# A change to a kernel

A Trainium2 kernel in raw Bass. Each change is traced through the code before it is run; then its result is given, and at the end why.

## The inputs

From the reference program:

~~~python
kernel_name = 'mk_gps_d1_gnn_r8_08c565'
~~~

The reference program's inputs, by name, type and shape:

~~~text
x: float32 [6250, 256]
src: int32 [100000]
dst: int32 [100000]
edge_attr_64: float32 [100000, 64]
node_vec1: float32 [6250, 1]
L0_gnn_W_self: float32 [256, 256]
L0_gnn_W_func: float32 [256, 256]
L0_gnn_W_att: float32 [1, 576]
L0_mix_Wq: float32 [256, 256]
L0_mix_bq: float32 [256]
L0_mix_Wk: float32 [256, 256]
L0_mix_bk: float32 [256]
L0_mix_Wv: float32 [256, 256]
L0_mix_bv: float32 [256]
L0_mix_Wo: float32 [256, 256]
L0_mix_bo: float32 [256]
L0_mix_W1: float32 [256, 1024]
L0_mix_b1: float32 [1024]
L0_mix_W2: float32 [1024, 256]
L0_mix_b2: float32 [256]
L0_mix_ln1_g: float32 [256]
L0_mix_ln1_b: float32 [256]
L0_mix_ln2_g: float32 [256]
L0_mix_ln2_b: float32 [256]
L0_ffn_router_w1: float32 [256, 128]
L0_ffn_router_b1: float32 [128]
L0_ffn_router_w2: float32 [128, 6]
L0_ffn_router_b2: float32 [6]
L0_ffn_expert_w1: float32 [6, 256, 256]
L0_ffn_expert_b1: float32 [6, 256]
L0_ffn_expert_w2: float32 [6, 256, 256]
L0_ffn_expert_b2: float32 [6, 256]
L0_ffn_expert_w3: float32 [6, 256, 256]
L0_ffn_expert_b3: float32 [6, 256]
~~~

## The kernel

This version passes the check below. Parts that the changes do not touch are left out, as marked.

~~~python
from contextlib import ExitStack
import concourse.bass as bass
from concourse import mybir
F32 = mybir.dt.float32
I32 = mybir.dt.int32
U32 = mybir.dt.uint32
BF16 = mybir.dt.bfloat16
F32R = mybir.dt.float32r
ALU = mybir.AluOpType
ACT = mybir.ActivationFunctionType
AX = mybir.AxisListType
N, D = 6250, 256
E, ED = 100000, 64
R = 125
GROUP = 2 * R
GROUPS = N // GROUP
BLOCKS = N // R
# ... lines 18 to 20 left out
QS, CS = 85, 10
# ... lines 22 to 33 left out
ORDER = {by: {w: n + 1 for n, w in enumerate(sorted(((k, what) for k in range(RUNS) for what in at),
                                                    key=lambda w: (RUN * w[0] + at[w[1]], first * w[0], list(at).index(w[1]))))}
# ... lines 36 to 44 left out
APART = 1e3
LEAST = -3e4
CHUNK = 32
SPLIT = 112
ATTRS = 3
# ... lines 50 to 62 stand in the diff
PB = 3
FOUT = [(GROUPS + FB - 1 - k) // FB for k in range(FB)]
TOUT = [(GROUPS + XB - 1 - k) // XB for k in range(XB)]
BIG = 1e30
EPS = 1e-5
# ... lines 68 to 71 left out
PACK = 9
# ... lines 73 to 75 left out
RANKS_IN = (6, 1, 1)
# ... lines 77 to 86 left out
    def did(self, ins):
        ins.then_inc(self.sem, 1)
        self.k += 1
# ... lines 90 to 93 left out
def freed(eng, sem, count):
    if not (isinstance(count, int) and count <= 0):
        eng.wait_ge(sem, count)
# ... lines 97 to 101 left out
def build(nc, x, src, dst, attr, wselfT, wfuncT, wfunc, att_nodes, att_edge, wq, wk, wv, wo, w1, w2,
# ... lines 103 to 105 left out
    with ctx:
        def sb(name, shape, dt=F32, stack=ctx):
            return stack.enter_context(nc.sbuf_tensor(name, shape, dt))
        sems = {}
        def s(name):
            if name not in sems:
                sems[name] = ctx.enter_context(nc.semaphore(name))
            return sems[name]
        xn_rows = nc.dram_tensor("xn_rows", (N, D), F32).ap()
# ... lines 115 to 127 left out
        def rows_of(t, g):
            v = t.rearrange("(g j p) d -> g p j d", j=2, p=R)
            return v[bass.ds(g, 1)].rearrange("g p j d -> (g p) j d")
        ident = sb("ident", [128, 128])
        bmask = sb("bmask", [128, 128])
# ... lines 133 to 166 left out
        spread = acc[0:BLOCKS, after_reset:after_reset + CS * QS // 2].bitcast(BF16)
# ... lines 168 to 175 left out
        p_phi = [acc[:, after_ew + (1 + k) * 2 * D:after_ew + (2 + k) * 2 * D].rearrange("p (j n) -> p j n", j=2)
                 for k in range(PB)]
        assert after_ew + (1 + PB) * 2 * D <= BLOCKS * (D + 1)
# ... lines 179 to 183 left out
        before = sb("before", [TABLES, 1])
        gates = sb("gates", [RUNS, TABLES + 2 + 3, RUN])
        spare = sb("spare", [128, 4 * 258])
        m_x, zrow = spare[0:R, 0:2 * D].rearrange("p (j n) -> p j n", j=2), spare[:, 2 * D:3 * D]
        p_v3 = sb("p_v3", [R, 2, 258])
        m_xr = p_v3[:].rearrange("p j n -> p (j n)")[:, 0:2 * D].rearrange("p (j n) -> p j n", j=2)
        work = sb("work", [128, 16 * 512])
        def w(k, shape, n=1):
            v = work[0:shape[0], 512 * k:512 * (k + n)]
            size = 1
            for a in shape[1:]:
                size *= a
            v = v[:, 0:size]
            if len(shape) == 3:
                v = v.rearrange("p (a b) -> p a b", a=shape[1])
            return v
        xn_in, xnT_in = w(0, [R, 2, D]), w(1, [128, 2, GROUP])
        f_self = w(1, [R, 2, D])
# ... lines 202 to 213 stand in the diff
        blocks_oh = w(14, [QS, CS, BLOCKS])
        m_q, m_e, m_r, m_n = w(2, [128, 2, GROUP]), w(3, [128, 2, GROUP]), w(4, [128, 2, GROUP]), w(5, [128, 2, GROUP])
        m_z, m_y, m_yb, m_yT = w(6, [R, 2, D]), w(7, [R, 2, D]), w(8, [R, 2, D]), w(9, [128, 2, GROUP])
        m_h = w(10, [128, FC, GROUP], 4)
# ... lines 218 to 271 left out
        kvbd = sb("kvbd", [128, 2, 128], stack=place)
        ksbd = sb("ksbd", [128, 2, 128], stack=place)
# ... lines 274 to 295 left out
        bank = [ctx.enter_context(nc.psum_tensor(f"bank{i}", [128, 512], F32)) for i in range(8)]
        def pt(b):
            return bank[b][:, 0:2 * GROUP].rearrange("p (c n) -> p c n", c=2)
        def pr_(b):
            return bank[b][0:R, :].rearrange("p (j n) -> p j n", j=2)
        def ph(b):
            return bank[b][:, :].rearrange("p (c n) -> p c n", c=2)
# ... lines 303 to 318 left out
        def scored(k, what):
# ... lines 320 to 322 left out
        chain = bank[2]
# ... lines 324 to 326 left out
        def _(sp):
            def load(sem, dst_, src_):
                sp.dma_start(dst_, src_).then_inc(s(sem), 16)
            def load_rows(sem, dst_, src_):
                for a, b in ((0, SPLIT), (SPLIT, R)):
                    sp.dma_start(dst_[a:b], src_[a:b]).then_inc(s(sem), 16)
            with nc.allow_non_contiguous_dma(reason="one index of each pair of edge tiles"):
# ... lines 334 to 336 left out
            def x_in(g):
                freed(sp, s("turned"), g - LN + 1)
                freed(sp, s(f"rows_out{g % LN}"), 32 * (g // LN))
                load_rows(f"group_in{g % LN}", n_x[g % LN], rows_of(x, g))
            attr_v = attr.rearrange("(p c k) f -> c p k f", p=R, k=CHUNK)
            def attr_in(c):
                freed(sp, s("attr_used"), c - ATTRS + 1)
                load_rows(f"third_in{c % ATTRS}", attr_s[:, c % ATTRS], attr_v[c])
# ... lines 345 to 352 left out
            load("w_in", wkv_s[:, :, 0:D], cols(wk))
            load("w_in", wkv_s[:, :, D:2 * D], cols(wv))
            x_in(2)
            attr_in(1)
            for g in range(3, LN):
# ... lines 358 to 368 left out
            def mix_weights(k):
                if k < 6:
                    load("w2_in", rv[:, k, :], rowvecs[k:k + 1, :].to_broadcast([R, D]))
                else:
                    to, src_ = ((wq_s[:], cols(wq)), (wo_s[:], cols(wo)), (w1_s[:], cols(w1)), (w2_s[:], cols(w2)),
                                (bv_bc[:], bkv[:, D:2 * D].to_broadcast([128, D])), (bq_c[:], bq), (b1_c[:], b1),
                                (rb2_bc[:], rb2.to_broadcast([R, EXPERTS])), (rb1_c[:], rb1), (eb_c[:, 0], eb1), (eb_c[:, 1], eb2),
                                (wself_s[:], cols(wselfT)), (rw1_s[:], cols(rw1)), (rw2_s[:], rw2))[k - 6]
                    load("w2_in", to, src_)
            def by_run(t):
                return t.rearrange("k (s z) -> s k z", z=RUN)
            for g in range(GROUPS):
                sp.wait_ge(s("normed"), g + 1)
                load_rows(f"rows_out{g % LN}", rows_of(xn_rows, g), n_x[g % LN])
                if g > 1:
                    columns_out(g - 2)
                    if g - 2 + LN < GROUPS:
                        x_in(g - 2 + LN)
# ... lines 387 to 404 left out
            def kv_in(g):
                k = g % LN
                if g < LN:
                    sp.wait_ge(s(f"rows_out{k}"), 32 * GIN[k])
# ... lines 409 to 416 stand in the diff
                    attr_in(c)
                if g < LOADS_MIX:
# ... lines 419 to 424 stand in the diff
            def relative_in(k):
                freed(sp, s("k_pe"), scored(k - 1, "s2"))
                load("rel_in", rel_oh[:, 0:RUN * R], rel_d[RUN * k:RUN * (k + 1)].rearrange("t e -> (t e)")[None, :].to_broadcast([128, RUN * R]))
            def run_in(k):
                h = k % 2
                freed(sp, s("k_dve"), scored(k - 2, "p"))
# ... lines 431 to 435 left out
            sp.wait_ge(s("v_ones"), 2 * PB + FB + 3)
# ... lines 437 to 439 left out
            for k in range(LN):
                sp.wait_ge(s(f"rows_out{k}"), 32 * GIN[k])
            sp.wait_ge(s("kv_done"), 1)
            def mix_in(g):
# ... lines 444 to 447 left out
                load_rows("m_xn", xn_in, rows_of(xn_rows, g))
            def self_out(g):
                sp.wait_ge(s("l_self"), g + 1)
                load_rows("self_out", rows_of(self_rows, g), l_self)
            def mix_out(g):
                sp.wait_ge(s("m_out"), g + 1)
                load_rows("m_stored", rows_of(mix_rows, g), m_o)
            def whole_in(g):
                freed(sp, s("m_out"), g)
                load_rows("m_whole", m_x, rows_of(x, g))
                load_rows("m_whole", m_xr, rows_of(xn_rows, g))
# ... lines 459 to 487 left out
            def group_in(g):
                freed(sp, s("c_t"), g - CBUF + 1)
                freed(sp, s("c_x1"), g - CBUF + 1)
                for to, rows in ((c_self, self_rows), (c_xn, xn_rows), (c_x2, mix_rows)):
                    load_rows(f"group_in{g % CBUF}", to[g % CBUF], rows_of(rows, g))
# ... lines 493 to 523 left out
            def block_out(b):
                sp.wait_ge(s("o_sum"), b + 1)
                load_rows(f"rows_out{4 + b % 2}", out[R * b:R * (b + 1)], o_out[b % 2])
# ... lines 527 to 538 left out
            for k in range(2):
                sp.wait_ge(s(f"rows_out{4 + k}"), 32 * (GIN[4 + k] + BLOCKS // 2))
        @block.gpsimd
        def _(pool):
# ... lines 543 to 553 left out
            pool.affine_select(out=ident[:], in_=ident[:], compare_op=ALU.not_equal, fill=1.0, base=0,
                               pattern=[[-1, 128]], channel_multiplier=1).then_inc(s("consts"), 1)
            bm = bmask[:].rearrange("p (b k) -> p b k", k=HEAD)
# ... lines 557 to 564 left out
            pool.memset(zeros, 0.0).then_inc(s("consts"), 1)
# ... lines 566 to 580 left out
            pool.wait_ge(s("a_done"), 4)
            pool.wait_ge(s("packed"), 1)
            for k in range(FB):
                pool.wait_ge(s(f"f_out{k}"), 32 * FOUT[k])
# ... lines 585 to 617 left out
        def _(pe):
            def mm(o, l, r, first, last_, **kw):
                return pe.matmul(o, l, r, start=first, stop=last_, **kw)
            pe.wait_ge(s("tab_v"), 1)
            pe.wait_ge(s("consts"), 4)
            for c in range(CS):
                for k in range(KEYS):
                    last = mm(bank[1][0:QS, c:c + 1], below[:, k, c::CS], ones_p[0:LISTS // KEYS, 0:1], k == 0, k == KEYS - 1)
            last.then_inc(s("tab_ps"), 1)
            pe.wait_ge(s("w_in"), 16 * LOADS_EARLY)
            for c in range(2):
                for o in range(2):
                    last = mm(bank[0][:, 2 * c:2 * c + 2], wfunc_s[:, o, c * 128:(c + 1) * 128],
# ... lines 631 to 636 left out
            def its_bank(kind, g, j):
                return bank[ROTATION[SLOT[kind, g, j] % len(ROTATION)]]
            def bank_read(kind, g, j):
                n = SLOT[kind, g, j] - len(ROTATION)
                if n >= 0:
                    was, g0, j0 = PRODUCTS[n]
                    pe.wait_ge(s(READ_BY[was]), g0 + 1 if was == "index" else 2 * g0 + j0 + 1)
            def transposes(g):
                pe.wait_ge(s("normed"), g + 1)
                freed(pe, s("columns"), g)
                for c in range(2):
                    for j in range(2):
                        last = pe.transpose(pt(2)[:, c, j * R:(j + 1) * R], n_x[g % LN][:, j, c * 128:(c + 1) * 128],
                                            ident[0:R, 0:R])
                last.then_inc(s("turned"), 1)
            def func(g, j):
                pe.wait_ge(s("columns"), g + 1)
                bank_read("func", g, j)
                for c in range(2):
                    last = mm(its_bank("func", g, j)[0:R, 0:D + 2], n_xT[g % XB][:, c, j * R:(j + 1) * R], wfuncT_s[:, c, :],
                              c == 0, c == 1)
                last.then_inc(s("func"), 1)
            def kv_part(g, j):
                pe.wait_ge(s(f"group_in{g % LN}"), 32 * GIN[g % LN] + 16 * (g // LN + 1))
# ... lines 661 to 676 stand in the diff
                bank_read("index", a, 0)
                for j in range(JH):
                    k = JH * (a % 2) + j
                    last = pe.transpose(its_bank("index", a, 0)[0:R, j * QS:(j + 1) * QS], (src_f, rel_l)[a // 2][:, k * R:(k + 1) * R],
# ... lines 681 to 687 stand in the diff
                if 0 <= i - 1 < GROUPS:
                    func(i - 1, 0)
                    func(i - 1, 1)
                if 8 <= i < 12:
                    index_columns(i - 8)
                if i == 0:
                    pe.wait_ge(s("tab_v"), 5)
                    for c in range(CS):
                        last = pe.transpose(its_bank("blocks", 0, c // JH)[0:BLOCKS, c % JH * QS:(c % JH + 1) * QS], blocks_oh[:, c, :],
                                            ident[0:QS, 0:QS])
                    last.then_inc(s("tab_ps"), 1)
            for i in range(GROUPS + 2):
                if i < GROUPS:
                    kv_part(i, 0)
                    kv_part(i, 1)
                if i == 1:
                    pe.wait_ge(s("scored"), 2 * GROUPS)
                    pe.transpose(bank[2][0:BLOCKS, 0:R], sc[:], ident[0:R, 0:R]).then_inc(s("look_ps"), 1)
# ... lines 706 to 713 stand in the diff
                for h in range(2):
                    bank_read("spread", k, h)
                    last = mm(its_bank("spread", k, h)[0:R, 0:JH * QS], s2_b[:, k, 0:R], spread[:, h * JH * QS:(h + 1) * JH * QS],
                              True, True)
            last.then_inc(s("look_ps"), 1)
            pe.wait_ge(s("a_done"), 4)
            pe.wait_ge(s("s2_spread"), 2 * PART)
            def queries(g):
                pe.wait_ge(s("m_xnT"), 16 * (g + 1))
                freed(pe, s("l_self"), g)
                for o in range(2):
                    for c in range(2):
                        last = mm(pt(0)[:, o, :], wq_s[:, c, o * 128:(o + 1) * 128], xnT_in[:, c, :], c == 0, c == 1)
                last.then_inc(s("m_q"), 1)
            def self_part(g):
                pe.wait_ge(s("m_qread"), 2 * (g + 1))
                pe.wait_ge(s("m_min"), 2 * (g + 1))
                for j in range(2):
                    for c in range(2):
                        last = mm(pr_(0)[:, j, :], xnT_in[:, c, j * R:(j + 1) * R], wself_s[:, c, :], c == 0, c == 1)
                last.then_inc(s("l_self_ps"), 1)
            def attention(g):
                pe.wait_ge(s("m_phi"), g + 1)
                freed(pe, s("m_yT"), g)
                for o in range(2):
                    last = mm(pt(1)[:, o, :], ksbd[:, o, :], m_n[:, o, :], True, True)
                last.then_inc(s("m_nd"), 1)
            def project(g):
                pe.wait_ge(s("m_att"), g + 1)
                for j in range(2):
                    for c in range(2):
                        last = mm(pr_(1)[:, j, :], m_e[:, c, j * R:(j + 1) * R], wo_s[:, c, :], c == 0, c == 1)
                last.then_inc(s("m_o_ps"), 1)
            def turn(g):
                pe.wait_ge(s("m_y"), g + 1)
                for c in range(2):
                    for j in range(2):
                        last = pe.transpose(pt(1)[:, c, j * R:(j + 1) * R], m_y[:, j, c * 128:(c + 1) * 128],
                                            ident[0:R, 0:R])
                last.then_inc(s("m_T"), 1)
            def hidden(g, f):
                pe.wait_ge(s("m_yT"), g + 1)
                freed(pe, s("m_hread"), g * 8 + f - 1)
                for c in range(2):
                    last = mm(bank[5 + f % 2][:, 0:GROUP], w1_s[:, c, f * 128:(f + 1) * 128], m_yT[:, c, :], c == 0, c == 1)
                last.then_inc(s("m_h"), 1)
            def down(g, j, h):
# ... lines 761 to 764 left out
                for f in range(h * FC // 2, (h + 1) * FC // 2):
                    last = mm(pr_(7)[:, j, :], m_h[:, f, j * R:(j + 1) * R], w2_s[:, f, :], f == 0, f == FC - 1)
                if h == 1:
                    last.then_inc(s("m_d"), 1)
            def look_up(k):
                pe.wait_ge(s("k_dve"), scored(k, "oh"))
                for z in range(RUN):
                    q, c = divmod(RUN * k + z, CS)
                    last = mm(k_look[:, PART * z:PART * (z + 1)], rel_oh[0:R, z * R:z * R + 128], s2_p[:, c * QS + q, :], True, True)
                last.then_inc(s("k_pe"), 1)
            def turn_scores(k):
                pe.wait_ge(s("k_dve"), scored(k, "u1"))
                pe.transpose(k_turn, k_u[:], ident[0:R, 0:R]).then_inc(s("k_pe"), 1)
            def ends(k):
                pe.wait_ge(s("k_dve"), scored(k, "sb"))
                mm(k_ends[:, 0:RUN], k_b[:, 0:1], ident[0:RUN, 0:RUN], True, True)
                mm(k_ends[:, RUN:2 * RUN], k_b[:, R - 1:R], ident[0:RUN, 0:RUN], True, True).then_inc(s("k_pe"), 1)
            def carried(k):
                pe.wait_ge(s("k_dve"), scored(k, "row"))
                mm(k_col, k_rows[0:1, 0, :], ones_row[:, 0:1], True, True)
                mm(k_moved, ones_row[:, 0:R], k_rows[0:1, 2, :], True, True).then_inc(s("k_pe"), 1)
            def turn_back(k):
                pe.wait_ge(s("k_dve"), scored(k, "p"))
                pe.transpose(k_far, k_e[:], ident[0:RUN, 0:RUN]).then_inc(s("k_pe"), 1)
# ... lines 789 to 793 left out
            def step(n):
# ... lines 795 to 797 left out
                mm(bank[3 + n % 2][0:R, 0:D + 1], onehot[:, n % AHEAD, :], ring[:, n % RING, 0:D + 1], True, True).then_inc(s("stepped"), 1)
# ... lines 799 to 804 left out
            def body(i, more=True):
# ... lines 806 to 831 left out
                if i + 1 < GROUPS:
                    down(i + 1, 1, 1)
                steps(i, 22, 30)
                if more:
# ... lines 836 to 853 stand in the diff
            for n in range(-LEAD, -ZS):
                scores(n)
            for i in range(-1, GROUPS):
                body(i, i < GROUPS - 2)
            def residual(g):
# ... lines 859 to 861 left out
                to = pr_(2 + 2 * (g % 2))
                mm(to, ident[0:R, 0:R], c_xn[k], True, False)
                pe.wait_ge(s("c_have"), 2 * g + 2)
                mm(to, ident[0:R, 0:R], c_self[k], False, True).then_inc(s("c_gnn"), 1)
            def norm_turn(g):
                pe.wait_ge(s("normed"), GROUPS + 2 * (g + 1))
                freed(pe, s("c_xT"), g)
                for c in range(2):
                    for j in range(2):
                        last = pe.transpose(pt(1)[:, c, j * R:(j + 1) * R],
                                            accv[:, 2 * g + j, c * 128:(c + 1) * 128], ident[0:R, 0:R])
                last.then_inc(s("c_T1"), 1)
            def router(g):
                pe.wait_ge(s("c_xT"), g + 1)
                freed(pe, s("c_lg"), g - 1)
                for c in range(2):
                    last = mm(bank[3 + 4 * (g % 2)][:, 0:GROUP], rw1_s[:, c, :], c_xT[g % 2][:, c, :], c == 0, c == 1)
                last.then_inc(s("c_rh_ps"), 1)
            def logits(g):
                pe.wait_ge(s("c_rh"), g + 1)
                for j in range(2):
                    last = mm(bank[3 + 4 * (g % 2)][0:R, 256 + 8 * j:256 + 8 * j + EXPERTS],
                              c_rh[g % 2][:, j * R:(j + 1) * R], rw2_s[:], True, True)
                last.then_inc(s("c_lg_ps"), 1)
            def ranks(p):
# ... lines 887 to 889 left out
                to = bank[RANKS_IN[p]]
                mm(to[0:R, 280:280 + n], tri, r_m[:, 0:n], True, False)
                mm(to[0:R, 280:280 + n], ones, r_cum[:, 0:n], False, True)
                mm(to[0:R, 272:272 + EXPERTS], ones, r_e[:, 0, :], True, True).then_inc(s("r_ps"), 1)
# ... lines 894 to 915 left out
            def tile_turn(k):
                pe.wait_ge(s(f"third_in{k % 3}"), 16 * (2 * AIN[k % 3] + k // 3 + 1))
                freed(pe, s("g_xT"), k)
                for c in range(2):
                    for j in range(JT):
                        last = pe.transpose(ph(0)[:, c, j * 128:(j + 1) * 128], g_x[k % 3][:, j, c * 128:(c + 1) * 128],
                                            ident[:])
                last.then_inc(s("g_T"), 1)
            def layer1(k):
# ... lines 925 to 927 left out
                for o in range(2):
                    for c in range(2):
                        last = mm(ph(2 + k % 2)[:, o, 0:T], g_w1[k % 2][:, c, o * 128:(o + 1) * 128],
                                  g_xT[k % 2][:, c, 0:T], c == 0, c == 1)
                last.then_inc(s("g_h1"), 1)
            def layer2(k):
# ... lines 934 to 936 left out
                for o in range(2):
                    for c in range(2):
                        last = mm(ph(4 + k % 2)[:, o, 0:T], g_w2[k % 2][:, c, o * 128:(o + 1) * 128],
                                  g_h1[k % 2][:, c, 0:T], c == 0, c == 1)
                last.then_inc(s("g_h2"), 1)
            def layer3(k):
# ... lines 943 to 945 left out
                for j in range(JT):
                    for c in range(2):
                        last = mm(ph(6 + k % 2)[:, j, :], g_h2[k % 2][:, c, j * 128:(j + 1) * 128],
# ... lines 949 to 967 left out
        def _(act):
# ... lines 969 to 981 left out
            def n_columns(g):
# ... lines 983 to 985 left out
                act.activation(n_xT[g % XB], pt(2), ACT.Copy).then_inc(s("columns"), 1)
            def func_copy(g, j):
                act.wait_ge(s("func"), 2 * g + j + 1)
                if j == 0:
                    freed(act, s(f"f_out{g % FB}"), 32 * (g // FB))
                of = bank[ROTATION[SLOT["func", g, j] % len(ROTATION)]]
                act.activation(f_s[g % FB][:, j, 0:D], of[0:R, 0:D], ACT.Copy).then_inc(s("f_done"), 1)
                act.activation(f_s[g % FB][:, j, D + 1:D + 2], of[0:R, D:D + 1], ACT.Copy).then_inc(s("f_done"), 1)
                act.activation(sc[:, 2 * g + j:2 * g + j + 1], of[0:R, D + 1:D + 2], ACT.Copy).then_inc(s("scored"), 1)
            def func_out(g):
                act.wait_ge(s("f_done"), 4 * g + 4)
                for a, b in ((0, SPLIT), (SPLIT, R)):
                    act.dma_start(rows_of(func_rows, g)[a:b], f_s[g % FB][a:b]).then_inc(s(f"f_out{g % FB}"), 16)
            def kv_parts(g, j):
                act.wait_ge(s("p1_kv"), 2 * g + j + 1)
# ... lines 1001 to 1009 stand in the diff
            for i in range(GROUPS + 3):
                if i < GROUPS:
                    n_rstd(i)
                if 0 <= i - 2 < GROUPS:
# ... lines 1014 to 1018 left out
                if i == 1:
                    act.wait_ge(s("tab_ps"), 3)
                    for h in range(2):
                        act.activation(spread[:, h * JH * QS:(h + 1) * JH * QS],
                                       bank[ROTATION[SLOT["blocks", 0, h]]][0:BLOCKS, 0:JH * QS], ACT.Copy).then_inc(s("spread"), 1)
            for g in range(GROUPS):
                for j in range(2):
                    kv_parts(g, j)
            act.wait_ge(s("look_ps"), 2)
            for k in range(PART):
                for h in range(2):
                    act.activation(s2_p[:, h * JH * QS:(h + 1) * JH * QS, k],
                                   bank[ROTATION[SLOT["spread", k, h] % len(ROTATION)]][0:R, 0:JH * QS],
                                   ACT.Copy).then_inc(s("s2_spread"), 1)
            def m_queries(g):
                act.wait_ge(s("m_min"), 2 * (g + 1))
                freed(act, s("m_o_ps"), g)
                act.activation(m_e, m_q, ACT.Exp).then_inc(s("m_exp"), 1)
                freed(act, s("m_phi"), g)
# ... lines 1038 to 1041 left out
            def m_turn(g):
                act.wait_ge(s("m_T"), g + 1)
                freed(act, s("m_h"), g * 8)
                act.activation(m_yT, pt(1), ACT.Copy).then_inc(s("m_yT"), 1)
            def m_hidden(g, f):
                act.wait_ge(s("m_h"), g * 8 + f + 1)
                freed(act, s("m_d"), 2 * g)
                act.activation(m_h[:, f], bank[5 + f % 2][:, 0:GROUP], ACT.Relu, bias=b1_c[:, f:f + 1]).then_inc(s("m_hread"), 1)
# ... lines 1050 to 1055 left out
            def shares(n):
                k, z = divmod(n, RUN)
                if z == 0:
                    act.wait_ge(s("k_dve"), scored(k, "ap"))
# ... lines 1060 to 1062 left out
            def rescale(k):
                act.wait_ge(s("k_dve"), scored(k, "cm"))
# ... lines 1065 to 1100 left out
            def self_copy(i):
                act.wait_ge(s("l_self_ps"), i + 1)
                freed(act, s("self_out"), 32 * i)
                act.activation(l_self, pr_(0), ACT.Copy).then_inc(s("l_self"), 1)
# ... lines 1105 to 1107 left out
            def clear(a, b):
                return act.activation(acc[:, a:b], zeros[0:R, 0:1].to_broadcast([R, b - a]), ACT.Copy).then_inc(s("cleared"), 1)
            m_norm(0)
            act.wait_ge(s("kv_done"), 1)
# ... lines 1112 to 1122 left out
            def have_self(g):
# ... lines 1124 to 1126 left out
                for j in range(2):
                    act.activation(c_self[k][:, j], c_self[k][:, j], ACT.Copy,
# ... lines 1129 to 1135 left out
            def norm_copy(g):
                act.wait_ge(s("c_T1"), g + 1)
                freed(act, s("c_rh_ps"), g - 1)
                act.activation(c_xT[g % 2], pt(1), ACT.Copy).then_inc(s("c_xT"), 1)
# ... lines 1140 to 1166 left out
            def turned(k):
                act.wait_ge(s("g_T"), k + 1)
                freed(act, s("g_h1"), k - 1)
                act.activation(g_xT[k % 2][:, :, 0:T], ph(0)[:, :, 0:T], ACT.Copy).then_inc(s("g_xT"), 1)
# ... lines 1171 to 1209 left out
        def _(v):
            t = Own(v, s("tab_own"), 0, 0)
            def p1_statistics(g):
                own = Own(v, s("p1a_own"), 2, g)
                v.wait_ge(s(f"group_in{g % LN}"), 32 * (g // LN + 1))
# ... lines 1215 to 1252 left out
            t.did(v.tensor_scalar(tabs[:, 4, :], tabs[:, 2, :], float(R), None, ALU.mult))
# ... lines 1254 to 1257 left out
            v.tensor_copy(wfuncT_s[:, :, D:D + 2], bank[0][:, 0:4].rearrange("p (c k) -> p c k", c=2)).then_inc(s("tab_v"), 1)
# ... lines 1259 to 1267 left out
            t.did(v.tensor_scalar(bk_p[:, PART, :], bk_p[:, 0, :], ident[0:PART, 0:1], None, ALU.mult))
            t.settle()
            t.did(v.scalar_tensor_tensor(bk_p[:, PART, :], bk_p[:, 1, :], ident[0:PART, 1:2], bk_p[:, PART, :], ALU.mult, ALU.add))
            t.settle()
            v.scalar_tensor_tensor(bk_p[:, PART, :], bk_p[:, 2, :], ident[0:PART, 2:3], bk_p[:, PART, :], ALU.mult,
# ... lines 1273 to 1279 left out
            def p1_edges(c):
                h = c % ATTRS
                v.wait_ge(s(f"third_in{h}"), 32 * (c // ATTRS + 1))
                v.tensor_tensor(attr_s[:, h], attr_s[:, h], awe[:, None, :].to_broadcast([R, CHUNK, ED]),
                                ALU.mult).then_inc(s("attr_mul"), 1)
# ... lines 1285 to 1287 left out
            def kv_phi(g):
                for j in range(2):
                    v.wait_ge(s("p1_exp"), 4 * g + 2 * j + 2)
                    freed(v, s("p1_sum"), 2 * (g - PB) + j + 1)
                    v.scalar_tensor_tensor(p_phi[g % PB][:, j], p_exp[:, j], 1.0, bank[ROTATION[SLOT["kv", g, j] % len(ROTATION)]][0:R, 0:D], ALU.min,
                                           ALU.add).then_inc(s("p1_phi"), 1)
# ... lines 1294 to 1306 left out
            def index_columns(a):
                v.wait_ge(s("a_ps"), a + 1)
                to = (a_src, a_rel)[a // 2]
                j0 = JH * (a % 2)
                v.tensor_copy(to[:, :, j0:j0 + JH].rearrange("p q j -> p j q"),
                              bank[ROTATION[SLOT["index", a, 0] % len(ROTATION)]][0:R, 0:JH * QS].rearrange("p (j q) -> p j q", q=QS)).then_inc(s("a_done"), 1)
            def segment_starts():
# ... lines 1314 to 1316 left out
                t.did(v.tensor_scalar(reset[:, 1:LROW], reset[:, 1:LROW], -BIG, None, ALU.mult))
# ... lines 1318 to 1325 left out
            def carry_gates():
# ... lines 1327 to 1332 left out
                t.did(v.tensor_tensor(carry, carry, run_on, ALU.mult))
                t.did(v.tensor_tensor(first, first, end, ALU.is_equal))
                t.settle()
                t.did(v.tensor_tensor(first, first, carry, ALU.mult))
                t.did(v.scalar_tensor_tensor(where, rel, 1.0, carry, ALU.add, ALU.mult))
                t.settle()
                v.tensor_scalar(where, where, -1.0, None, ALU.add).then_inc(s("gates"), 1)
                v.tensor_scalar(carry, carry, BIG, -BIG, ALU.mult, ALU.add).then_inc(s("gates"), 1)
                v.tensor_scalar(run_on, first, BIG, -BIG, ALU.mult, ALU.add).then_inc(s("gates"), 1)
            def pack_blocks():
# ... lines 1343 to 1347 left out
                to = blk_s.rearrange("p (g z) -> p g z", z=PACK)
                t.did(v.scalar_tensor_tensor(to, each[:, :, PACK:2 * PACK], 64.0, each[:, :, 0:PACK], ALU.mult, ALU.add))
                t.settle()
                t.did(v.scalar_tensor_tensor(to, each[:, :, 2 * PACK:3 * PACK], 4096.0, to, ALU.mult, ALU.add))
                t.settle()
                n = ZS - 3 * PACK
                t.did(v.scalar_tensor_tensor(to[:, :, 0:n], each[:, :, 3 * PACK:ZS], 262144.0, to[:, :, 0:n], ALU.mult, ALU.add))
                t.settle()
                t.did(v.tensor_copy(blk_pk[:], blk_s))
                t.settle()
                v.sem_inc(s("packed"), 1)
            for q in range(EPACK):
# ... lines 1360 to 1366 stand in the diff
            for h in range(2):
                v.memset(rowt[:, h, 0, R:R + 1], 0.0).then_inc(s("v_ones"), 1)
            for g in range(GROUPS):
                if g + 1 < GROUPS:
# ... lines 1371 to 1395 left out
            for g in range(GROUPS):
# ... lines 1397 to 1399 left out
                if g == 2:
                    v.wait_ge(s("look_ps"), 1)
                    t.did(v.tensor_copy(s2_c[:, 0, :], bank[2][0:BLOCKS, 0:R]))
                    t.settle()
                    parts(lambda k: s2_c[:, k, :], lambda k: s2_b[:, k, 0:R], "s2_parts")
            for k in range(LN):
                v.wait_ge(s(f"rows_out{k}"), 32 * GIN[k])
            v.wait_ge(s("kv_done"), 1)
# ... lines 1408 to 1420 stand in the diff
                v.tensor_tensor(wself_s[:, c, c * 128:(c + 1) * 128], wself_s[:, c, c * 128:(c + 1) * 128], ident[:],
                                ALU.subtract).then_inc(s("wself"), 1)
            def blocks_of(i):
                _, values = nc.values_load_multi_w_load_instructions(
# ... lines 1425 to 1434 left out
            def scaled(own, z, mv_, rstd_, j):
                own.did(v.tensor_scalar(z[:, j], z[:, j], mv_[:, j, 0:1], rstd_[:, j:j + 1], ALU.subtract, ALU.mult))
            def by_row(z, to, k, op):
                return v.tensor_tensor(to, z, rv[:, k:k + 1, :].to_broadcast([R, 2, D]), op)
# ... lines 1439 to 1458 left out
            def m_quotient(own, g):
# ... lines 1460 to 1462 left out
                v.tensor_tensor(m_e, m_n, m_q, ALU.mult).then_inc(s("m_att"), 1)
# ... lines 1464 to 1482 left out
            def m_gained(own):
                own.settle()
                own.did(by_row(m_z, m_z, 1, ALU.mult))
# ... lines 1486 to 1513 left out
            def m_gained2(own):
                own.settle()
                own.did(by_row(m_z2, m_z2, 4, ALU.mult))
# ... lines 1517 to 1525 left out
                own.settle()
                own.end()
                v.tensor_tensor(m_o, m_o, m_x, ALU.add).then_inc(s("m_out"), 1)
            def second_half(g):
# ... lines 1530 to 1540 stand in the diff
            m_residual(0)
            m_affine(0)
            m_keep(0)
            v.memset(zrow, 0.0).then_inc(s("zrow"), 1)
            def one_hot(k):
                v.wait_ge(s("rel_in"), 16 * (k + 1))
                v.tensor_scalar(rel_oh[:], rel_oh[:], iota_p[:], None, ALU.is_equal).then_inc(s("k_dve"), 1)
            def of_target(k):
                v.wait_ge(s("k_pe"), scored(k, "s2"))
                v.tensor_reduce(k_u[:], k_look[0:R].rearrange("p (z k) -> p z k", k=PART), AX.X, ALU.add).then_inc(s("k_dve"), 1)
            def of_source(k):
                v.wait_ge(s("k_dve"), scored(k, "u0"))
                v.wait_ge(s(f"rows_in{k % 3}"), 16 * RUN * (k // 3 + 1))
                v.tensor_tensor(k_u[:], k_u[:], ring[:, RUN * (k % 3):RUN * (k % 3 + 1), D + 1], ALU.add).then_inc(s("k_dve"), 1)
            def of_edge(k):
                v.wait_ge(s("k_pe"), scored(k, "ut"))
                v.wait_ge(s(f"run_in{k % 2}"), 64 * (k // 2 + 1))
                v.tensor_tensor(k_e[:], k_turn, rowt[:, k % 2, 1, 0:R], ALU.add).then_inc(s("k_dve"), 1)
            def leaky(k):
                v.wait_ge(s("k_dve"), scored(k, "t"))
                v.scalar_tensor_tensor(k_e[:], k_e[:], 0.01, k_e[:], ALU.mult, ALU.max).then_inc(s("k_dve"), 1)
            def forward(k):
                v.wait_ge(s("k_dve"), scored(k, "le"))
                v.tensor_tensor_scan(k_f[:], rowt[:, k % 2, 0, 0:R], k_e[:], -BIG, ALU.add, ALU.max).then_inc(s("k_dve"), 1)
            def backward(k):
                v.wait_ge(s("k_dve"), scored(k, "sf"))
                v.tensor_tensor_scan(k_b[:, ::-1], rowt[:, k % 2, 0, R:0:-1], k_f[:, ::-1], -BIG, ALU.add, ALU.max).then_inc(s("k_dve"), 1)
            def running(k):
                v.wait_ge(s("k_pe"), scored(k, "fl"))
# ... lines 1570 to 1576 left out
            def carries(k):
                v.wait_ge(s("k_dve"), scored(k, "run"))
# ... lines 1579 to 1581 left out
                v.wait_ge(s("k_dve"), scored(k, "max"))
                v.tensor_tensor(k_rows[:, 2, :], k_rows[:, 1, :], was, ALU.subtract).then_inc(s("k_dve"), 1)
            def moved(k):
                v.wait_ge(s("k_pe"), scored(k, "col"))
                v.tensor_copy(k_mi[:], k_col).then_inc(s("k_dve"), 1)
                freed(v, s("k_corr"), k)
                v.scalar_tensor_tensor(k_cm[:], frel[:, k % 2, :], iota_p[0:R], k_moved, ALU.is_equal, ALU.mult).then_inc(s("k_dve"), 1)
            def whole_max(k):
                v.wait_ge(s("k_dve"), scored(k, "mi"))
                v.tensor_tensor_scan(k_f[:], rowt[:, k % 2, 0, 0:R], k_b[:], k_mi[:], ALU.add, ALU.max).then_inc(s("k_dve"), 1)
            def below_max(k):
                v.wait_ge(s("k_dve"), scored(k, "f2"))
                v.tensor_tensor(k_e[:], k_e[:], k_f[:], ALU.subtract).then_inc(s("k_dve"), 1)
            def kept(k):
                v.wait_ge(s("k_pe"), scored(k, "pt"))
# ... lines 1597 to 1624 left out
            def steps(i, at, z0, z1):
                for z in range(z0, z1):
# ... lines 1627 to 1637 left out
                    to = accv[:, bass.ds(at[z], 1), :].rearrange("p b n -> p (b n)")
                    v.scalar_tensor_tensor(to, to, corr[:, k % 2, y:y + 1], bank[3 + n % 2][0:R, 0:D + 1], ALU.mult,
# ... lines 1640 to 1739 left out
            def rows(g):
# ... lines 1741 to 1744 left out
                for j in range(2):
                    v.scalar_tensor_tensor(c_x1[k][:, j], accv[:, 2 * g + j, 0:D], rden[:, 2 * g + j:2 * g + j + 1],
                                           pr_(2 + 2 * k)[:, j], ALU.mult, ALU.add).then_inc(s("c_r"), 1)
# ... lines 1748 to 1757 left out
            def norm(g):
                k = g % 2
                v.wait_ge(s("rstd"), 2 * GROUPS + g + 1)
                for j in range(2):
                    b = 2 * g + j
                    v.tensor_scalar(accv[:, b, 0:D], c_x1[k][:, j], mv_b[:, b, 0:1], rstd_b[:, b:b + 1], ALU.subtract,
                                    ALU.mult).then_inc(s("normed"), 1)
# ... lines 1765 to 1982 left out
~~~

## The check

Each version is built for the chip and then run in the instruction-level simulator with its race detector on. The run must end, and the outputs must be finite and agree with the reference within bounds. A version can fail by a data race, a semaphore race, a deadlock, NaN or inf, wrong values, a read of memory that it has not written, or a refusal by the build. The simulator fills memory that was never written with NaN and refuses most reads of bytes that still belong to an earlier tile. The race detector takes semaphore waits and drains, with what follows from them, as order. Queue order serves between TensorE's matmuls and transposes, except in the row-tile case below; on another engine it does not order a compute instruction's write after an earlier compute instruction's read, whatever the distance. It also counts as data races, when nothing orders them, two engines on one PSUM bank and 32-partition quadrant, reads included; two matmuls from different row tiles of one tiling mode into one bank and quadrant; and two Pool instructions in which different Q7 cores both read or both write the same 16 partitions, the cores being counted from each operand's start partition. A wait on an engine's compute instruction covers its earlier compute instructions. Most reads of SBUF or PSUM bytes last written under another tensor's name are refused, padding included.

## Change 1, to the kernel above

~~~diff
--- before.py
+++ after.py
@@ -50,13 +50,13 @@
 AIN = [(GROUPS + ATTRS - 1 - k) // ATTRS for k in range(ATTRS)]
 LN = 6
 CBUF = 4
-ROTATION = (0, 1, 3, 4, 5, 6)
+ROTATION = (0, 1, 3, 4, 5)
 PRODUCTS = [("blocks", 0, 0), ("blocks", 0, 1)] + [(kind, g, j) for i in range(1, GROUPS + 1) for kind, g, j in
             [("func", i - 1, 0), ("func", i - 1, 1)] + ([("index", i - 8, 0)] if 8 <= i < 12 else [])] + [
             ("kv", g, j) for g in range(GROUPS) for j in range(2)] + [("spread", k, h) for k in range(PART) for h in range(2)]
 EARLY_ATTR = 8
 SLOT = {p: n for n, p in enumerate(PRODUCTS)}
-READ_BY = {"func": "scored", "kv": "p1_phi", "index": "a_done", "blocks": "spread"}
+READ_BY = {"func": "scored", "kv": "p1_phi", "index": "a_done", "blocks": "spread", "spread": "s2_spread"}
 GIN = [(GROUPS + LN - 1 - k) // LN for k in range(LN)]
 XB = 4
 FB = 3
@@ -202,12 +202,12 @@
         n_x = [w(4 + k, [R, 2, D]) for k in range(LN)]
         n_xT = [w(k, [128, 2, GROUP]) for k in (2, 3, 0, 1)]
         n_again = [w(4 + k, [128, 2, GROUP]) for k in range(LN)]
+        sum_s, sum_t = w(8, [128, 2, D]), w(9, [128, 2, D])
         wkv_s, zeros = w(12, [128, 2, 2 * D], 2), w(15, [128, 260])
         eps_c = sb("eps_c", [R, 1])
         bv_bc = sb("bv_bc", [128, D])
         ones_p = sb("ones_p", [128, 128], BF16)
-        p_v = [[spare[0:R, (2 * k + j) * 258:(2 * k + j + 1) * 258].rearrange("p (c n) -> p c n", c=2) for j in range(2)]
-               for k in range(2)] + [[p_v3[:, j, :].rearrange("p (c n) -> p c n", c=2) for j in range(2)]]
+        p_x = [spare[0:R, 516 * k:516 * (k + 1)].rearrange("p (j n) -> p j n", j=2) for k in range(2)] + [p_v3[:]]
         l_self = sb("l_self", [R, 2, D])[:]
         iota_n = w(0, [LISTS // KEYS, STEPS], 2)
         below = acc[0:LISTS // KEYS, 5000:5000 + KEYS * STEPS // 2].bitcast(BF16).rearrange("p (k n) -> p k n", k=KEYS)
@@ -409,8 +409,16 @@
                 sp.wait_ge(s(f"tiles_out{g % XB}"), 16 * (g // XB + 1))
                 freed(sp, s("p1_kv"), 2 * (g - LN + 1))
                 load(f"group_in{k}", n_again[k].rearrange("p c n -> p (c n)"), xnT_d[g])
+            def rows_again(g):
+                sp.wait_ge(s(f"rows_out{g % LN}"), 32 * (g // LN + 1))
+                if g < PB:
+                    sp.wait_ge(s(f"f_out{g}"), 32 * FOUT[g])
+                freed(sp, s("p1_sum"), 2 * (g - PB + 1))
+                load_rows(f"f_out{g % PB}", p_x[g % PB][:, :, 0:D], rows_of(xn_rows, g))
             for g in range(LN - 1):
                 kv_in(g)
+                if g < PB:
+                    rows_again(g)
             for g in range(GROUPS):
                 c = g + EARLY_ATTR + ATTRS - 1
                 if c < GROUPS:
@@ -419,6 +427,8 @@
                     mix_weights(g)
                 if g + LN - 1 < GROUPS:
                     kv_in(g + LN - 1)
+                if g + PB < GROUPS:
+                    rows_again(g + PB)
                 if g == GROUPS - EARLY_ATTR + 1:
                     sp.wait_ge(s("attr_used"), GROUPS)
                     load("ew_out", ew_d.rearrange("t e -> (t e)").rearrange("(p k) -> p k", p=R), ew_n)
@@ -661,16 +671,16 @@
                 bank_read("kv", g, j)
                 to = its_bank("kv", g, j)
                 for c in range(2):
-                    mm(to[0:R, :], n_again[g % LN][:, c, j * R:(j + 1) * R], wkv_s[:, c, :], c == 0, False,
+                    mm(to[0:R, 0:D], n_again[g % LN][:, c, j * R:(j + 1) * R], wkv_s[:, c, 0:D], c == 0, False,
                        skip_group_check=True)
                 last = mm(to[0:R, 0:D], ones_p[0:PART, 0:R], bk_p[:, PART, :], False, True, skip_group_check=True)
                 last.then_inc(s("p1_kv"), 1)
             def kv_sum(g, j):
                 pe.wait_ge(s("p1_phi"), 2 * g + j + 1)
-                pe.wait_ge(s("p1_v"), 2 * g + j + 1)
+                pe.wait_ge(s(f"f_out{g % PB}"), 32 * FOUT[g % PB] + 32 * (g // PB + 1))
                 for c in range(2):
-                    last = mm(bank[7][:, c * 129:(c + 1) * 129], p_phi[g % PB][:, j, c * 128:(c + 1) * 128],
-                              p_v[g % PB][j][:, c, :], False, False, skip_group_check=True)
+                    last = mm(bank[7 - c][:, 0:D + 1], p_phi[g % PB][:, j, c * 128:(c + 1) * 128],
+                              p_x[g % PB][:, j, 0:D + 1], False, False, skip_group_check=True)
                 last.then_inc(s("p1_sum"), 1)
             def index_columns(a):
                 pe.wait_ge(s("l_done"), a // 2 + 1)
@@ -681,7 +691,8 @@
                                         ident[0:QS, 0:QS])
                 last.then_inc(s("a_ps"), 1)
             pe.wait_ge(s("v_ones"), 2 * PB + FB + 3)
-            mm(bank[7][:, 0:258], zeros[:, 0:128], zeros[:, 0:258], True, False, skip_group_check=True)
+            for c in range(2):
+                mm(bank[7 - c][:, 0:D + 1], zeros[:, 0:128], zeros[:, 0:D + 1], True, False, skip_group_check=True)
             for i in range(GROUPS + 1):
                 if i < GROUPS:
                     transposes(i)
@@ -706,8 +717,9 @@
                 if i >= 2:
                     kv_sum(i - 2, 0)
                     kv_sum(i - 2, 1)
-            mm(bank[7][:, 0:258], zeros[:, 0:128], zeros[:, 0:258], False, True,
-               skip_group_check=True).then_inc(s("kv_done"), 1)
+            for c in range(2):
+                last = mm(bank[7 - c][:, 0:D + 1], zeros[:, 0:128], zeros[:, 0:D + 1], False, True, skip_group_check=True)
+            last.then_inc(s("kv_done"), 1)
             pe.wait_ge(s("spread"), 2)
             pe.wait_ge(s("s2_parts"), PART)
             for k in range(PART):
@@ -836,18 +848,29 @@
                     turn(i + 2)
                 steps(i, 30, ZS)
             pe.wait_ge(s("w2_in"), 16 * LOADS_MIX)
+            pe.wait_ge(s("kvbd"), 2)
+            for d in range(2):
+                for c in range(2):
+                    last = pe.transpose(bank[3][:, d * D + c * 128:d * D + (c + 1) * 128], sum_s[:, c, d * 128:(d + 1) * 128], ident[:])
+            last.then_inc(s("kv_done"), 1)
             queries(0)
-            pe.wait_ge(s("kvbd"), 4)
+            pe.wait_ge(s("kvbd"), 3)
+            for c in range(2):
+                for d in range(2):
+                    last = mm(bank[4][:, c * 128:(c + 1) * 128], sum_t[:, d, c * 128:(c + 1) * 128],
+                              wkv_s[:, d, D + c * 128:D + (c + 1) * 128], d == 0, d == 1)
+            last.then_inc(s("kv_done"), 1)
+            pe.wait_ge(s("kvbd"), 7)
             for c in range(2):
                 last = pe.transpose(bank[7][:, c * 128:(c + 1) * 128], kvbd[:, c, :], ident[:])
             last.then_inc(s("kv_done"), 1)
             attention(0)
-            pe.wait_ge(s("kvbd"), 5)
+            pe.wait_ge(s("kvbd"), 8)
             for c in range(2):
                 last = mm(bank[7][:, c * D:(c + 1) * D], kvbd[:, c, :], wo_s[:, c, :], True, True)
             last.then_inc(s("kv_done"), 1)
             pe.wait_ge(s("wself"), 2)
-            pe.wait_ge(s("kvbd"), 6)
+            pe.wait_ge(s("kvbd"), 9)
             project(0)
             self_part(0)
             turn(0)
@@ -1001,9 +1024,6 @@
                 kv = bank[ROTATION[SLOT["kv", g, j] % len(ROTATION)]][0:R, :]
                 freed(act, s("p1_phi"), 2 * (g - 1) + j + 1)
                 act.activation(p_exp[:, j], kv[:, 0:D], ACT.Exp).then_inc(s("p1_exp"), 1)
-                freed(act, s("p1_sum"), 2 * (g - PB) + j + 1)
-                act.activation(p_v[g % PB][j][:, :, 0:128], kv[:, D:2 * D].rearrange("p (c n) -> p c n", c=2),
-                               ACT.Copy).then_inc(s("p1_v"), 1)
                 act.wait_ge(s("p1_exp"), 4 * g + 2 * j + 1)
                 act.activation(kv[:, 0:D], kv[:, 0:D], ACT.Relu).then_inc(s("p1_exp"), 1)
             act.wait_ge(s("v_ones"), 2 * PB + FB + 3)
@@ -1360,7 +1380,7 @@
                 t.did(v.memset(powers[:, q, :], float(8 ** q)))
             for k in range(PB):
                 for j in range(2):
-                    v.memset(p_v[k][j][:, :, 128:129], 1.0).then_inc(s("v_ones"), 1)
+                    v.memset(p_x[k][:, j, D:D + 1], 1.0).then_inc(s("v_ones"), 1)
             for k in range(FB):
                 v.memset(f_s[k][:, :, D:D + 1], 1.0).then_inc(s("v_ones"), 1)
             v.memset(rel_oh[:, RUN * R:], 0.0).then_inc(s("v_ones"), 1)
@@ -1408,13 +1428,17 @@
             v.wait_ge(s("w2_in"), 16 * LOADS_MIX)
             v.wait_ge(s("consts"), CONSTS)
             for c in range(2):
-                t.did(v.scalar_tensor_tensor(kvbd[:, c, :], bv_bc[:, c * 128:(c + 1) * 128],
-                                             bank[7][:, c * 129 + 128:c * 129 + 129],
-                                             bank[7][:, c * 129:c * 129 + 128], ALU.mult, ALU.add))
+                v.tensor_copy(sum_s[:, c, :], bank[7 - c][:, 0:D]).then_inc(s("kvbd"), 1)
+            v.wait_ge(s("kv_done"), 2)
+            v.tensor_copy(sum_t.rearrange("p d n -> p (d n)"), bank[3][:, :]).then_inc(s("kvbd"), 1)
+            v.wait_ge(s("kv_done"), 3)
+            for c in range(2):
+                t.did(v.scalar_tensor_tensor(kvbd[:, c, :], bv_bc[:, c * 128:(c + 1) * 128], bank[7 - c][:, D:D + 1],
+                                             bank[4][:, c * 128:(c + 1) * 128], ALU.mult, ALU.add))
             t.settle()
             for c in range(2):
                 v.tensor_tensor(kvbd[:, c, :], kvbd[:, c, :], bmask[:], ALU.mult).then_inc(s("kvbd"), 1)
-                v.tensor_scalar(ksbd[:, c, :], bmask[:], bank[7][:, c * 129 + 128:c * 129 + 129], None,
+                v.tensor_scalar(ksbd[:, c, :], bmask[:], bank[7 - c][:, D:D + 1], None,
                                 ALU.mult).then_inc(s("kvbd"), 1)
             v.wait_ge(s("w2_in"), 16 * LOADS_MIX)
             for c in range(2):
@@ -1530,11 +1554,11 @@
                 own = Own(v, s("mc_own"), 6, g)
                 own.k = 2
                 return own
-            v.wait_ge(s("kv_done"), 2)
+            v.wait_ge(s("kv_done"), 4)
             v.tensor_copy(kvbd[:], bank[7][:, 0:2 * 128].rearrange("p (c n) -> p c n", c=2)).then_inc(s("kvbd"), 1)
             m_clip(0)
             m_sum(0)
-            v.wait_ge(s("kv_done"), 3)
+            v.wait_ge(s("kv_done"), 5)
             v.tensor_copy(wo_s[:], bank[7][:, :].rearrange("p (c n) -> p c n", c=2)).then_inc(s("kvbd"), 1)
             m_attention(0)
             m_biased(0)
~~~

### Trace

1. The diff, in its order:
   - ROTATION drops bank 6, leaving five banks. READ_BY gains `"spread": "s2_spread"`.
   - sum_s and sum_t are views of work slots 8 and 9. p_v becomes p_x, three buffers [R, 2, 258] in spare and p_v3.
   - SP gains rows_again(g), which loads xn_rows into p_x on f_out{g % PB}.
   - kv_part computes only key columns 0:D. kv_sum multiplies phi by p_x into banks 7 and 6, 257 columns each. The zero matmuls now open and close both banks.
   - The PE mix prologue gains transposes into bank 3 and products into bank 4. kvbd waits become 2, 3, 7, 8, 9.
   - ACT loses the p_v copy and p1_v. The ones memset goes to p_x.
   - V copies banks 7 and 6 to sum_s and bank 3 to sum_t, then builds kvbd from bank 4. Its later kv_done waits become 4 and 5.

2. ROTATION and SLOT by number. PRODUCTS holds 2 blocks, then 2 func for each of GROUPS = 6250/250 = 25 groups (50), 4 index, 50 kv: 106 entries, slots 0 to 105. The spreads follow, slots 106 to 105 + 2*PART. PART is defined in an omitted line. The bk_p code sums over `ident[0:PART, 0:1]`, `1:2` and `2:3`, using rows `bk_p[:, 0, :]`, `1` and `2`, and puts the result in row PART. Rows 1 and 2 are read after row PART is first written, so PART is not 1 or 2. In the passing code, with six banks, PART = 4 or more would make bank_read look up READ_BY["spread"], a missing key. PART is therefore 3, giving spread slots 106 to 111.

3. Is bank reuse still guarded? bank_read looks back five slots.
   - func(0,0) is slot 2, n = -3, no wait.
   - Slot 5 looks at slot 0, blocks (0,0): wait spread >= 1. ACT makes the spread copies at its `i == 1`, after tab_ps 3.
   - Slot 5 is func(1,1), issued on PE at i = 2. The blocks transposes are issued at i = 0, so they come first. ACT reaches its i = 1 without needing func(1,1): func handling starts at `i - 3`. This closes.
   - A middle kv slot looks at an earlier kv and waits p1_phi. V issues phi after `p1_exp` 4g+2j+2, the Relu, which follows the Exp on ACT. With the value half gone no other reader remains, so the guard suffices.

4. The spread tail, run by hand. Slots 106 to 110 look at slots 101 to 105, all kv, waiting p1_phi up to 50. V reaches 50 without the spreads. Banks are 1, 3, 4, 5 for residues 1 to 4 and 0 for residue 0.
   Slot 111 is (k=2, h=1): n = 106, PRODUCTS[106] = ("spread", 0, 0). The wait is `pe.wait_ge(s("s2_spread"), 2*0 + 0 + 1)`, that is s2_spread >= 1.

5. Who raises s2_spread, and when? Only the ACT copies: `ACT.Copy).then_inc(s("s2_spread"), 1)`, standing behind `act.wait_ge(s("look_ps"), 2)`. look_ps gets 1 from the transpose of sc at PE i = 1. Its second increment is `last.then_inc(s("look_ps"), 1)`, indented outside both spread loops, so it hangs on the matmul of slot 111. That matmul stands behind the s2_spread wait. PE waits for ACT's first copy; ACT waits for PE's sixth matmul. Could the sc transpose supply the 2? It increments once, and V's `look_ps` 1 matches that. Could ACT reach a copy by another path? No printed line does so. In the old code slot 111 looked at slot 105, a kv, so no such edge existed. The cycle is fixed by program order and holds on every schedule.

6. Does anything fail before it? rows_again(0) waits `rows_out0` 32, then `f_out0` 32*FOUT[0] = 32*9 = 288. ACT's stores have finished by then, so the shared semaphore has no overlapping increments. The load brings it to 320, and kv_sum(0) waits 288 + 32 = 320. For g = 3, SP waits p1_sum 2, meaning kv_sum(0) read its buffer, and then f_out0 rises to 352, matching kv_sum(3). For g = 24, k = 0: p1_sum >= 44, final count 288 + 32*9 = 576. The pool's wait for 288 stays monotone.

7. Can SP stall here? rows_again(g+3) needs kv_sum(g), which PE issues after kv_part(g+2). Its load was issued earlier by kv_in, which runs five groups ahead. This closes. The ones column: `v.memset(p_x[k][:, j, D:D + 1], 1.0)` makes 3*2 = 6 increments, unchanged, and PE waits v_ones. The DMA writes columns 0:256 only, the matmul reads 0:257, so no unwritten byte is read.

8. Banks 6 and 7 in this phase: start matmuls cover 0:257 on all 128 partitions, setting the bits before accumulation with start False. 257 fp32 fit a bank. Bank 6 has left the rotation, so nothing printed disturbs it.

9. The prologue after kv_done: V's sum_s copies wait kv_done 1; kvbd counts are 2, 3, then 3+4 = 7, 8, 9; kv_done counts 2, 3, 4, 5 match PE's issues. sum_t is read by PE before m_yT in slot 9 is written behind m_T. wkv_s in slots 12 and 13 is read before m_h is written behind PE's hidden. These close, though PE does not reach them: it is held at slot 111 beforehand.

10. Weighing: every earlier access followed above is ordered, and the products before slot 111 find their banks read. The one fault is certain: PE holds at s2_spread >= 1 while ACT holds at look_ps >= 2. The forecast is a run that stops there with both engines waiting.

Verdict before the run: it deadlocks (chance of passing: 3 in 100).

### Result

The version deadlocked.

~~~text
DeadlockException: Deadlock detected!
simulate(): machine quiescent with 25 timeline(s) still parked — deadlock:
  core 0 I-19004: parked on SemWait { wait: SyncWait { sync_type: semaphore, id: 191, ant_name: Some("look_ps"), wait_mode: sem_ge_imm, wait_value: Some(2), wait_reg: None }, receive_overhead_ns: 8 }
  core 0 I-2501: parked on SemWait { wait: SyncWait { sync_type: semaphore, id: 166, ant_name: Some("stepped"), wait_mode: sem_ge_imm, wait_value: Some(1), wait_reg: None }, receive_overhead_ns: 8 }
  core 0 I-29227: parked on SemWait { wait: SyncWait { sync_type: semaphore, id: 145, ant_name: Some("kv_done"), wait_mode: sem_ge_imm, wait_value: Some(2), wait_reg: None }, receive_overhead_ns: 7 }
[cut]
~~~

## Trying a fix

Steps 4 and 5 found this: I-19004, parked on look_ps at 2, is ACT before its spread copies. PE's slot 111 needs s2_spread 1 first. Signalling each spread product and waiting per copy breaks the cycle while keeping five banks and their guard.

~~~diff
--- before.py
+++ after.py
@@ -728,5 +728,5 @@
                     last = mm(its_bank("spread", k, h)[0:R, 0:JH * QS], s2_b[:, k, 0:R], spread[:, h * JH * QS:(h + 1) * JH * QS],
                               True, True)
-            last.then_inc(s("look_ps"), 1)
+                    last.then_inc(s("look_ps"), 1)
             pe.wait_ge(s("a_done"), 4)
             pe.wait_ge(s("s2_spread"), 2 * PART)
@@ -1045,7 +1045,7 @@
                 for j in range(2):
                     kv_parts(g, j)
-            act.wait_ge(s("look_ps"), 2)
             for k in range(PART):
                 for h in range(2):
+                    act.wait_ge(s("look_ps"), 2 + 2 * k + h)
                     act.activation(s2_p[:, h * JH * QS:(h + 1) * JH * QS, k],
                                    bank[ROTATION[SLOT["spread", k, h] % len(ROTATION)]][0:R, 0:JH * QS],
~~~

The sc transpose brings look_ps to 1 and the six spread products to 2 through 7. ACT's first copy needs only slot 106, so slot 111 finds s2_spread 1 and the last copy finds 7. V's wait for 1 keeps its meaning. A left-out wait that takes 2 for all products would now pass early, and the mix prologue, never reached in the failing run, could hide a second fault; its printed counts close. Chance of passing: 82 in 100.

The patched version passed the check.

The run confirms the cycle is gone and nothing behind it fails in the simulator; it was not run on a chip. The patch cures the fault, keeps the change whole, and costs five more `look_ps` increments and waits. "never reached in the failing run" is false of VectorE: `kv_done` at 2 is its wait inside the prologue. The forecast's early wait on `look_ps` was a guess at left-out lines; the pass speaks against it.

## Why change 1 failed

The rule is that a wait may not depend on an increment placed behind it in its own queue. The order of waits in the code decides the case. Before the change, with six banks, slot 111 looked back to slot 105, a kv product, so one `look_ps` increment after the whole batch was harmless. A chip would hang too (not run): the Trainium skill's "Debugging Trainium Hangs" lists unsatisfiable semaphore waits as a cause.

The trace in hindsight. The trace's forecast was right, and by the right cause; steps 4 and 5 decide it and hold. The recounts agree: 106 products before the spreads, FOUT[0] = 9, `f_out0` at 288, 320, 352 and 576, `kvbd` at 2, 3, 7, 8, 9. Step 2 derived PART = 3 from printed uses, since its definition is left out. The pass of the patched version, which keeps the new loads, banks 6 and 7 and the prologue, agrees with steps 6 to 9 in the simulator only.

To carry over. When a bank rotation is shortened, recompute which earlier product each slot now looks back to, the last slots above all, and check that its reader is not waiting, directly or through another engine, for an increment placed behind that slot's own wait.
